# A change to a kernel

A Trainium2 kernel in raw Bass. Each change is traced through the code before it is run; then its result is given, and at the end why.

## The inputs

From the reference program:

~~~python
kernel_name = 'mk_vit_tower_postln_d1_tok_img768_r4_9e1d5a'
~~~

The reference program's inputs, by name, type and shape:

~~~text
x: float32 [16, 3, 64, 64]
L0_tok_W0: float32 [64, 48]
L0_tok_b0: float32 [64]
L0_tok_W1: float32 [64, 192]
L0_tok_b1: float32 [64]
L0_tok_W2: float32 [64, 768]
L0_tok_b2: float32 [64]
L0_tok_Wf: float32 [192, 192]
L0_tok_bf: float32 [192]
L0_tok_idx0: int32 [4096]
L0_tok_idx1: int32 [1024]
L0_tok_idx2: int32 [256]
L0_attn_Wq: float32 [192, 192]
L0_attn_Wk: float32 [192, 192]
L0_attn_Wv: float32 [192, 192]
L0_attn_Wo: float32 [192, 192]
L0_attn_Wg: float32 [192, 192]
L0_attn_lr_weight: float32 [12, 1, 192]
L0_attn_lr_bias: float32 [12, 1]
L0_attn_learnable_token_idx: float32 [16]
L0_attn_norm_weight: float32 [12, 16]
L0_attn_norm_bias: float32 [12, 16]
L0_attn_post_norm_weight: float32 [192]
L0_attn_post_norm_bias: float32 [192]
L0_attn_W1: float32 [12, 16, 64]
L0_attn_b1: float32 [12, 1, 64]
L0_attn_W2: float32 [12, 64, 16]
L0_attn_b2: float32 [12, 1, 16]
L0_ffn_w1: float32 [192, 96]
L0_ffn_b1: float32 [96]
L0_ffn_w2: float32 [96, 8]
L0_ffn_b2: float32 [8]
L0_ffn_down_w: float32 [8, 192, 256]
L0_ffn_down_b: float32 [8, 256]
L0_ffn_up_w: float32 [8, 256, 192]
L0_ffn_gamma: float32 [192]
L0_ffn_beta: float32 [192]
~~~

## The kernel

This version passes the check below. Parts that the changes do not touch are left out, as marked.

~~~python
import numpy as np
import concourse.bass as bass
from concourse import mybir
from contextlib import ExitStack
F32 = mybir.dt.float32
U32 = mybir.dt.uint32
ALU = mybir.AluOpType
ACT = mybir.ActivationFunctionType
AX = mybir.AxisListType.X
P = 128
B, T, W = 16, 256, 192
NH, D, F = 12, 16, 64
# ... lines 13 to 15 left out
NU = NS * B // BH
# ... lines 17 to 66 left out
def tokenizer(nc, A, hT, LR, ident):
# ... lines 68 to 81 left out
    with ExitStack() as ctx:
# ... lines 83 to 120 left out
        with nc.Block() as block:
            @block.sync
            def _(sp):
# ... lines 124 to 127 left out
                loads = [
# ... lines 129 to 132 left out
                    (bias01[0:EMB, :], A["b0"]), (bias01[EMB:P, :], A["b1"]), (bias2[:], A["b2"]),
# ... lines 134 to 169 left out
            def _(pe):
# ... lines 171 to 227 left out
                for i in range(NS // 2):
                    for half, (m0, m1) in enumerate(((0, P), (P, W))):
                        pb = bank_free(J_H + 3 * i + half)
                        nc.tensor.matmul(pb[0:m1 - m0, :], WfA[:, m0:m1], yA[:, 2 * i:2 * i + 2], start=True, stop=False)
                        nc.tensor.matmul(pb[0:m1 - m0, :], WfB[:, m0:m1], yB[:, 2 * i:2 * i + 2],
# ... lines 233 to 240 left out
            def _(act):
                def job(k, out, in_, func=ACT.Copy, **kw):
                    act.wait_ge(filled, k + 1)
                    nc.scalar.activation(out, in_, func, **kw).then_inc(act_emptied, 1)
                for k in range(4):
                    job(J_T1 + k, X1T[:, k // 2, (k % 2) * BANK:(k % 2 + 1) * BANK], bank[(J_T1 + k) % NBANK][0:K1, :])
                for k in range(4):
                    job(J_T2 + k, X2T[:, 2 * k:2 * k + 2, :].rearrange("p j n -> p (j n)"),
                        bank[(J_T2 + k) % NBANK][0:K2, :])
                x0 = X0T[:].rearrange("p (b t n) -> p b t n", b=B, t=2)
                for k in range(8):
                    job(J_T0 + k, x0[:, 4 * (k // 2):4 * (k // 2) + 4, k % 2, :],
                        bank[(J_T0 + k) % NBANK][0:K0, :].rearrange("p (b n) -> p b n", b=4))
                act.wait_ge(weights_loaded, 16 * 13)
                for k in range(8):
                    job(J_Y0 + k, YA[0:EMB, k * BANK:(k + 1) * BANK], bank[(J_Y0 + k) % NBANK][0:EMB, :],
                        ACT.Identity, bias=bias01[0:EMB, 0:1])
                for i in range(NS // 2):
                    if i >= 2:
                        act.wait_ge(h_stored[i % 2], 32 * (i // 2))
                    k = J_H + 3 * i
                    job(k, HA[:, i % 2, :], bank[k % NBANK][:, :])
                    job(k + 2, LE[:, i * BANK:(i + 1) * BANK], bank[(k + 2) % NBANK][0:NH, :], ACT.Exp, scale=-1.0)
            @block.vector
            def _(dve):
                dve.wait_ge(weights_loaded, 16 * 13)
                for k in range(2):
                    dve.wait_ge(filled, J_Y1 + k + 1)
                    nc.vector.tensor_scalar(Y1[EMB:P, 8 * k:8 * k + 8, 1:T1 + 1],
                                            bank[(J_Y1 + k) % NBANK][EMB:P, :].rearrange("p (b t) -> p b t", b=8),
                                            bias01[EMB:P, 0:1], None, ALU.add).then_inc(dve_emptied, 1)
                dve.wait_ge(filled, J_Y2 + 1)
                nc.vector.tensor_scalar(Y2[:, :, 1:T2 + 1],
                                        bank[J_Y2 % NBANK][0:EMB, 0:B * T2].rearrange("p (b t) -> p b t", b=B),
                                        bias2[:, 0:1], None, ALU.add).then_inc(dve_emptied, 1)
                for Y, rows, t in ((Y1, slice(EMB, P), T1), (Y2, slice(0, EMB), T2)):
                    if t == T1:
                        dve.wait_ge(dve_emptied, 3)
                    nc.vector.tensor_copy(Y[rows, :, 0:1], Y[rows, :, 1:2]).then_inc(padded, 1)
                    nc.vector.tensor_copy(Y[rows, :, t + 1:t + 2], Y[rows, :, t:t + 1]).then_inc(padded, 1)
                dve.wait_ge(padded, 4)
                nc.vector.tensor_tensor(D1[EMB:P], Y1[EMB:P, :, 1:T1 + 2], Y1[EMB:P, :, 0:T1 + 1],
                                        ALU.subtract).then_inc(padded, 1)
                nc.vector.tensor_tensor(D2[:], Y2[:, :, 1:T2 + 2], Y2[:, :, 0:T2 + 1], ALU.subtract).then_inc(padded, 1)
                dve.wait_ge(padded, 6)
                for Y, Df, rows, t, out in ((Y1, D1, slice(EMB, P), T1, YA), (Y2, D2, slice(0, EMB), T2, YB)):
                    R = T // t
                    o = out[rows, :].rearrange("p (b k r) -> p b k r", b=B, r=R)
                    for r in range(R):
                        w = (r + 0.5) / R - 0.5
                        first = 0 if w < 0 else 1
                        w = w + 1.0 if w < 0 else w
                        q = nc.vector.scalar_tensor_tensor(o[:, :, :, r], Df[rows, :, first:first + t], w,
                                                           Y[rows, :, first:first + t], ALU.mult, ALU.add)
                    q.then_inc(levels_done, 1)
                for i in range(NS // 2):
                    k = J_H + 3 * i + 1
                    if i >= 2:
                        dve.wait_ge(h_stored[i % 2], 32 * (i // 2))
                    dve.wait_ge(filled, k + 1)
                    nc.vector.tensor_copy(HB[0:WB, i % 2, :], bank[k % NBANK][0:WB, :]).then_inc(dve_emptied, 1)
                dve.wait_ge(filled, J_LR + 1)
                nc.vector.tensor_scalar(LR[:], bank[J_LR % NBANK][:, 0:NU * NH], float(D), float(D),
                                        ALU.mult, ALU.add).then_inc(lr_steps, 1)
                dve.wait_ge(lr_steps, 1)
# ... lines 306 to 315 stand in the diff
PADDED = SLOTS + [None] * (-NJ % 4)
# ... lines 317 to 325 stand in the diff
             + ["z1b0", "z1b1", "x2", "w10", "w11", "b10", "b11"])
POOL_STEPS = ["k_bd", "q_bd", "t0", "t1", "t2", "b2_copy", "zb_mask", "zb_half", "zb_quarter", "zb_fold", "out"]
DVE_OF = {"w21": "b2"}
def count_of(engine, job):
    if engine == "act":
        return ACT_STEPS.index(job) + 1
    return DVE_STEPS.index(DVE_OF.get(job, job)) + 1
def scan(nc, A, hT, attn, q_dram, LR, ident):
    with ExitStack() as ctx:
        sb = lambda name, shape: ctx.enter_context(nc.sbuf_tensor(name, shape, F32))
        two = lambda name, shape: [sb(f"{name}_{i}", shape) for i in range(2)]
        sem = lambda name: ctx.enter_context(nc.semaphore(name))
        HD, HF, HP = NH * D, NH * F, NH * P
        block_mask = sb("block_mask", [P, P])
        neg_tril = sb("neg_tril", [P, P])
        neg_last = sb("neg_last", [P, P])
        tok = sb("tok", [P, MB])
        half_last = sb("half_last", [P, 2])
        recip = sb("recip", [P, MB])
        lnw, lnb, lnw2 = sb("lnw", [P, HD]), sb("lnb", [P, HD]), sb("lnw2", [P, HD])
        WqkvA, WqkvB = sb("WqkvA", [P, 3 * W]), sb("WqkvB", [WB, 3 * W])
        w2_small = sb("w2_small", [P, NH // 2, D])
        W1s = two("W1s", [P, HF])
        b1s = two("b1s", [P, HF])
        W2s = two("W2s", [P, HP // 2])
        W2T = two("W2T", [P, HF])
        b2s = two("b2s", [P, HD])
        hA, hB = two("hA", [P, P]), two("hB", [WB, P])
        QKV = sb("QKV", [P, 3 * W])
        K_bd, Q_bd = two("K_bd", [P, HP]), sb("Q_bd", [P, HP])
        KT, QT = sb("KT", [P, HP]), two("QT", [P, HP])
        M1T, M2T = two("M1T", [P, HP]), sb("M2T", [P, HP])
        target, tt = two("target", [P, HD]), sb("tt", [P, HD])
        x, x_sq, arg, th = sb("x", [P, HF]), sb("x_sq", [P, HF]), sb("arg", [P, HF]), sb("th", [P, HF])
        tmp, dg = sb("tmp", [P, HF]), sb("dg", [P, HF])
        X2 = two("X2", [P, HF])
        X2T, XbT = two("X2Tr", [P, HF]), sb("XbT", [P, HF])
        xb, X2b = sb("xb", [P, HF]), sb("X2b", [P, HF])
        Zm, Zb, b2_copy = sb("Zm", [P, HP]), sb("Zb", [P, HP]), sb("b2_copy", [P, HD])
        z, zc, zs, xh, g = sb("z", [P, HD]), sb("zc", [P, HD]), sb("zs", [P, HD]), sb("xh", [P, HD]), sb("g", [P, HD])
        st = sb("st", [P, 8, NH])
        G2, G2bd, GT = two("G2v", [P, HD]), two("G2bd", [P, HP]), sb("GT", [P, HP])
        G1 = sb("G1v", [P, HF])
        out = two("scan_out", [P, HD])
        bank = [ctx.enter_context(nc.psum_tensor(f"scan_bank{i}", [P, BANK], F32)) for i in range(NBANK)]
        consts_loaded, consts_made, state_made = sem("consts_loaded"), sem("consts_made"), sem("state_made")
        pe_filled, act_done, dve_done, pool_done = sem("pe_filled"), sem("act_done"), sem("dve_done"), sem("pool_done")
        h_loaded = [sem("h_loaded0"), sem("h_loaded1")]
        out_stored = [sem("out_stored0"), sem("out_stored1")]
        q_stored, first_projected, first_copied = sem("q_stored"), sem("first_projected"), sem("first_copied")
        done = {"act": act_done, "dve": dve_done}
        per = {"act": len(ACT_STEPS), "dve": len(DVE_STEPS), "pool": len(POOL_STEPS), "pe": NJ}
        class Step:
            def __init__(self, i, c):
                self.i, self.c = i, c
                self.n, self.u, self.p = c % 2, (c - 1) % 2, c % 2
            def at(self, each, k, back=0):
                const = each * (self.c - back) + k
                return const if isinstance(self.i, int) else self.i * (2 * each) + const
        def bank_of(s, job):
            return bank[(s.c * NP + SLOT_OF[job]) % NBANK]
        def act_at(s, name, back=0):
            return s.at(per["act"], ACT_STEPS.index(name) + 1, back)
        def dve_at(s, name, back=0):
            return s.at(per["dve"], DVE_STEPS.index(name) + 1, back)
# ... lines 391 to 412 left out
        with nc.Block() as block:
            @block.sync
            def _(sp):
# ... lines 416 to 435 left out
                def first(s):
# ... lines 437 to 444 left out
                    sp.wait_ge(act_done, act_at(s, "proj1"))
                    store_q(slice(1, 2))
                def body(s):
                    sp.wait_ge(pe_filled, pe_at(s, "proj1", 1))
                    load_h(bass.ds(s.i * 2 + (s.c + 2), 1), s.n)
                    sp.wait_ge(act_done, act_at(s, "proj1"))
                    store_q(bass.ds(s.i * 2 + (s.c + 1), 1))
                    sp.wait_ge(pool_done, pool_at(s, "out"))
                    sp.dma_start(attn[bass.ds(s.i * 2 + (s.c - 1), 1), :, :].rearrange("u p k -> (u p) k"),
                                 out[s.p][:]).then_inc(out_stored[s.p], 16)
                def last(s):
                    sp.wait_ge(pool_done, pool_at(s, "out"))
                    sp.dma_start(attn[NU, :, :], out[s.p][:]).then_inc(out_stored[s.p], 16)
# ... lines 458 to 464 left out
            def _(pe):
# ... lines 466 to 476 left out
                def proj(s):
                    pe.wait_ge(h_loaded[1 - s.n], s.i * 32 + 32 * ((s.c + 1) // 2 + 1))
                    for k in range(2):
                        projection(free(s, f"proj{k}"), k, 1 - s.n).then_inc(pe_filled, 1)
# ... lines 481 to 485 left out
                def kq(s):
                    pe.wait_ge(pool_done, pool_at(s, "k_bd"))
                    for k in range(3):
                        transposes(s, "kqT", k, K_bd[s.n], range(4 * k, 4 * k + 4))
                    pe.wait_ge(pool_done, pool_at(s, "q_bd"))
                    for k in range(3):
                        transposes(s, "kqT", 3 + k, Q_bd, range(4 * k, 4 * k + 4))
                def w2T(s):
                    transposes(s, "w2T", 0, W2s[s.p], range(4))
                    transposes(s, "w2T", 1, W2s[s.p], range(4, 6))
                def m1(s):
                    pe.wait_ge(act_done, act_at(s, "kqT5"))
                    for k in range(3):
                        pb = free(s, f"m1{k}")
                        for m in range(4):
                            h = 4 * k + m
                            q = nc.tensor.matmul(head(pb, m, P), head(KT, h, P), head(QT[s.n], h, P), start=True, stop=True)
                        q.then_inc(pe_filled, 1)
                def z1(s):
                    if not (isinstance(s.i, int) and s.c == 0):
                        pe.wait_ge(dve_done, dve_at(s, "w11", 1))
                    by64(s, "z1", lambda o, h: nc.tensor.matmul(o, head(KT, h, P), head(W1s[s.n], h, F), start=True, stop=True))
                def by64(s, job, product):
                    for k, hs in enumerate((range(8), range(8, 12))):
                        pb = free(s, f"{job}{k}")
                        for m, h in enumerate(hs):
                            q = product(head(pb, m, F), h)
                        q.then_inc(pe_filled, 1)
                def xT(s):
                    pe.wait_ge(dve_done, dve_at(s, "x2"))
                    transposes(s, "xT", 0, X2[s.n], range(4))
                    transposes(s, "xT", 1, X2[s.n], range(4, 6))
                def xbT(s):
                    transposes(s, "xbT", 0, X2b, range(4))
                    transposes(s, "xbT", 1, X2b, range(4, 6))
                def split_jobs(s, job, product):
                    for k in range(4):
                        pb = free(s, f"{job}{k}")
                        for m, h in enumerate(SPLIT[k]):
                            q = product(head(pb, m, P), h)
                        q.then_inc(pe_filled, 1)
                def attn2(s):
                    pe.wait_ge(act_done, act_at(s, "xbT1", 1))
                    split_jobs(s, "attn", lambda o, h: nc.tensor.matmul(
                        o, head(X2T[s.p][rows_of(h)], h // 2, P), head(XbT[rows_of(h)], h // 2, P), start=True, stop=True))
                def z2b(s):
                    pe.wait_ge(dve_done, dve_at(s, "attn3"))
                    def product(o, h):
                        nc.tensor.matmul(o, head(XbT[rows_of(h)], h // 2, P), head(W2s[s.p][rows_of(h)], h // 2, P),
                                         start=True, stop=False)
                        return nc.tensor.matmul(o, head(M2T, PLACE[h], P), head(G2bd[s.p], h, P), start=False, stop=True)
                    split_jobs(s, "z2b", product)
                def w2(s):
                    for k, qs in enumerate((range(4), range(4, 6))):
                        pb = free(s, f"w2{k}")
                        for m, q2 in enumerate(qs):
                            for par in range(2):
                                h = 2 * q2 + par
                                q = nc.tensor.matmul(pb[rows_of(par), m * P:(m + 1) * P], head(X2[s.p], h, F),
                                                     head(G2bd[s.p], h, P), start=True, stop=True)
                        if k == 1:
                            q = nc.tensor.matmul(pb[:, 2 * P:2 * P + HD], neg_last[:], G2[s.p][:], start=True, stop=True)
                        q.then_inc(pe_filled, 1)
                def skip(s, a, b=None):
                    pe.wait_ge(pe_filled, s.at(NJ, SLOTS.index(a)))
                    pe.sem_inc(pe_filled, (SLOTS.index(b) if b else NJ) - SLOTS.index(a))
# ... lines 552 to 562 stand in the diff
                    skip(s, "b10")
                def body(s):
# ... lines 565 to 583 stand in the diff
                        return nc.tensor.matmul(o, head(M1T[s.u], h, P), head(G1, h, F), start=False, stop=True)
                    by64(s, "z1b", product)
                    by64(s, "w1", lambda o, h: nc.tensor.matmul(o, head(K_bd[s.u], h, P), head(G1, h, F), start=True, stop=True))
                    xT(s)
                    pe.wait_ge(act_done, act_at(s, "gelu_b"))
                    xbT(s)
                    for k, c in enumerate((slice(0, BANK), slice(BANK, HF))):
                        pb = free(s, f"b1{k}")
                        nc.tensor.matmul(pb[:, 0:c.stop - c.start], neg_last[:], G1[:, c],
                                         start=True, stop=True).then_inc(pe_filled, 1)
                def last(s):
                    attn2(s)
                    skip(s, "z20", "z2b0")
                    z2b(s)
                pe.wait_ge(consts_loaded, 16 * (14 + 2 * BH))
                pe.wait_ge(consts_made, 5)
                pe.wait_ge(state_made, 9)
                pe.wait_ge(h_loaded[0], 32)
                for k in range(2):
                    projection(bank[k], k, 0).then_inc(first_projected, 1)
                pe.wait_ge(first_copied, 3)
                steps(pe, first, body, last)
            @block.scalar
            def _(act):
                def skip(s, a, b=None):
                    act.wait_ge(act_done, s.at(per["act"], ACT_STEPS.index(a)))
                    act.sem_inc(act_done, (ACT_STEPS.index(b) if b else len(ACT_STEPS)) - ACT_STEPS.index(a))
                def evac(s, job, dst, width=BANK, **kw):
                    act.wait_ge(pe_filled, pe_at(s, job))
                    nc.scalar.activation(dst, bank_of(s, job)[:, 0:width], ACT.Copy, **kw).then_inc(act_done, 1)
                def proj(s):
                    act.wait_ge(pool_done, pool_at(s, "t2"))
                    act.wait_ge(q_stored, s.at(16, 16))
                    for k in range(2):
                        evac(s, f"proj{k}", QKV[:, k * 288:(k + 1) * 288], 288)
                def kq(s):
                    for k in range(3):
                        evac(s, f"kqT{k}", KT[:, k * BANK:(k + 1) * BANK])
                    for k in range(3):
                        evac(s, f"kqT{3 + k}", QT[s.n][:, k * BANK:(k + 1) * BANK])
                def wide(s, job, dst, **kw):
# ... lines 625 to 633 stand in the diff
                    if not (isinstance(s.i, int) and s.c == 1):
                        act.wait_ge(pool_done, pool_at(s, "zb_fold", 1))
                    for k in range(4):
                        act.wait_ge(pe_filled, pe_at(s, f"z2b{k}"))
# ... lines 638 to 654 stand in the diff
                    first_layer(s)
                    act.wait_ge(dve_done, dve_at(s, "z1b1"))
                    nc.scalar.activation(X2b[:], xb[:], ACT.Gelu_apprx_tanh).then_inc(act_done, 1)
# ... lines 658 to 663 stand in the diff
                for k in range(2):
                    act.wait_ge(first_projected, k + 1)
                    nc.scalar.activation(QKV[:, k * 288:(k + 1) * 288], bank[k][:, 0:288], ACT.Copy).then_inc(first_copied, 1)
                steps(act, first, body, last)
            @block.gpsimd
            def _(pool):
                TT = nc.gpsimd.tensor_tensor
                def skip(s, a, b=None):
                    pool.wait_ge(pool_done, s.at(per["pool"], POOL_STEPS.index(a)))
                    pool.sem_inc(pool_done, (POOL_STEPS.index(b) if b else len(POOL_STEPS)) - POOL_STEPS.index(a))
                def step(ins):
                    ins.then_inc(pool_done, 1)
                def masked(dst, src):
                    step(TT(dst[:].rearrange("p (h b d) -> p h b d", h=NH, b=BH),
                            bcast(src.rearrange("p (h d) -> p h d", h=NH), 2, BH),
                            bcast(block_mask[:].rearrange("p (b d) -> p b d", b=BH), 1, NH), ALU.mult))
                def inputs(s):
                    Q, K, V = (QKV[:, k * W:(k + 1) * W] for k in range(3))
                    masked(K_bd[s.n], K)
                    masked(Q_bd, Q)
                    step(TT(tt[:], K, V, ALU.subtract))
                    pool.wait_ge(pool_done, pool_at(s, "t0"))
                    step(TT(tt[:], tt[:], lnb[:], ALU.add))
                    pool.wait_ge(pool_done, pool_at(s, "t1"))
                    step(TT(target[s.n][:], tt[:], lnw[:], ALU.mult))
                def output(s):
                    pool.wait_ge(act_done, act_at(s, "z2b3"))
                    step(TT(Zb[:].rearrange("p (h n) -> p h n", n=P), Zb[:].rearrange("p (h n) -> p h n", n=P),
                            bcast(block_mask[:, :], 1, NH), ALU.mult))
                    by_image = Zb[:].rearrange("p (h b d) -> p h b d", h=NH, b=BH)
                    n = BH
                    for name in ("zb_mask", "zb_half", "zb_quarter"):
                        pool.wait_ge(pool_done, pool_at(s, name))
                        n //= 2
                        if n > 1:
                            step(TT(by_image[:, :, 0:n], by_image[:, :, 0:n], by_image[:, :, n:2 * n], ALU.add))
                        else:
                            step(TT(out[s.p][:].rearrange("p (h d) -> p h d", h=NH), by_image[:, :, 0], by_image[:, :, 1],
                                    ALU.add))
                    pool.wait_ge(pool_done, pool_at(s, "zb_fold"))
                    step(TT(out[s.p][:], out[s.p][:], b2_copy[:], ALU.add))
                def first(s):
                    pool.wait_ge(first_copied, 3)
                    inputs(s)
                    skip(s, "b2_copy")
                def body(s):
                    pool.wait_ge(act_done, act_at(s, "proj1", 1))
                    pool.wait_ge(pe_filled, pe_at(s, "w11", 1))
                    inputs(s)
                    step(nc.gpsimd.tensor_copy(b2_copy[:], b2s[s.p][:]))
                    pool.wait_ge(out_stored[s.p], s.i * 16 + 16)
                    output(s)
                def last(s):
                    skip(s, "k_bd", "b2_copy")
                    step(nc.gpsimd.tensor_copy(b2_copy[:], b2s[s.p][:]))
                    pool.wait_ge(out_stored[s.p], 16 * (NU // 2 + 1))
                    output(s)
                pool.wait_ge(consts_loaded, 16 * (14 + 2 * BH))
                steps(pool, first, body, last)
            @block.vector
            def _(dve):
                def skip(s, a, b=None):
                    dve.wait_ge(dve_done, s.at(per["dve"], DVE_STEPS.index(a)))
                    dve.sem_inc(dve_done, (DVE_STEPS.index(b) if b else len(DVE_STEPS)) - DVE_STEPS.index(a))
                def own(s, name):
                    dve.wait_ge(dve_done, dve_at(s, name))
                def step(ins):
                    ins.then_inc(dve_done, 1)
                V = nc.vector
                by_head = lambda ap: ap.rearrange("p (h d) -> p h d", h=NH)
                stat = lambda k: bcast(st[:, k, :], 2, D)
                def halves(s, job, emit):
                    for k, c in enumerate((slice(0, BANK), slice(BANK, HF))):
                        dve.wait_ge(pe_filled, pe_at(s, f"{job}{k}"))
                        step(emit(c, bank_of(s, f"{job}{k}")[:, 0:c.stop - c.start]))
                def attention(s, banks):
                    for k in banks:
                        dve.wait_ge(pe_filled, pe_at(s, f"attn{k}"))
                        n0 = PLACE[SPLIT[k][0]] * P
                        step(V.scalar_tensor_tensor(heads4(M2T[:, n0:n0 + len(SPLIT[k]) * P]),
                                                    split_bank(bank_of(s, f"attn{k}"), k), 1.0,
                                                    split_mask(neg_tril, k), ALU.add, ALU.mult))
                def diagonal(s, job, fold, dst, b2):
                    for k in range(4):
                        dve.wait_ge(pe_filled, pe_at(s, f"{job}{k}"))
                        step(V.tensor_tensor(split_view(Zm[:], k), split_bank(bank_of(s, f"{job}{k}"), k),
                                             split_mask(block_mask, k), ALU.mult))
                    own(s, f"{job}3")
                    step(V.tensor_reduce(z[:], Zm[:].rearrange("p (h b d) -> p h d b", h=NH, b=BH), AX, ALU.add))
# ... lines 753 to 759 stand in the diff
                    skip(s, "z1b0", "x2")
                    x2(s)
                    skip(s, "w10")
                def m1(s):
                    for k in range(3):
                        dve.wait_ge(pe_filled, pe_at(s, f"m1{k}"))
                        step(V.scalar_tensor_tensor(heads4(M1T[s.n][:, k * BANK:(k + 1) * BANK]),
                                                    heads4(bank_of(s, f"m1{k}")[:, :]), 1.0,
                                                    bcast(neg_tril[:, :], 1, 4), ALU.add, ALU.mult))
                def first_layer(s):
                    halves(s, "z1", lambda c, pb: V.tensor_tensor(x[:, c], pb, b1s[s.n][:, c], ALU.add))
                    dve.wait_ge(act_done, act_at(s, "sq"))
                    step(V.tensor_scalar(tmp[:], x_sq[:], GELU_A, 1.0, ALU.mult, ALU.add))
                    own(s, "cube")
                    step(V.tensor_tensor(arg[:], tmp[:], x[:], ALU.mult))
                def x2(s):
# ... lines 776 to 790 stand in the diff
                    own(s, "mean")
                    step(V.scalar_tensor_tensor(by_head(zc[:]), stat(0), -1.0 / D, by_head(z[:]), ALU.mult, ALU.add))
                    own(s, "center")
                    step(V.tensor_tensor(zs[:], zc[:], zc[:], ALU.mult))
                    own(s, "square")
                    step(V.tensor_reduce(st[:, 1, :], by_head(zs[:]), AX, ALU.add))
                    own(s, "var")
                    rsqrt(nc, step, lambda name: own(s, name), st[:, 2, :], st[:, 6, :], st[:, 7, :], st[:, 1, :],
                          D * EPS_INNER, "r_")
                    step(V.scalar_tensor_tensor(by_head(xh[:]), by_head(zc[:]), float(D) ** 0.5, stat(2), ALU.mult, ALU.mult))
                    own(s, "xhat")
                    step(V.tensor_tensor(zs[:], xh[:], lnw2[:], ALU.mult))
                    own(s, "gxh0")
                    dve.wait_ge(pool_done, pool_at(s, "t2", 1))
                    step(V.tensor_tensor(g[:], zs[:], target[s.u][:], ALU.add))
                    own(s, "gxh")
                    step(V.tensor_reduce(st[:, 3, :], by_head(g[:]), AX, ALU.add))
                    step(V.tensor_tensor(zs[:], g[:], xh[:], ALU.mult))
                    own(s, "gx_xh")
                    step(V.tensor_reduce(st[:, 4, :], by_head(zs[:]), AX, ALU.add))
                    unit = s.i * (2 * NH) + (s.c - 1) * NH
                    step(V.scalar_tensor_tensor(st[:, 5, :], st[:, 2, :], float(D) ** 0.5, LR[:, bass.ds(unit, NH)],
                                                ALU.mult, ALU.mult))
                    halves(s, "w2", lambda c, pb: V.scalar_tensor_tensor(
                        W2s[s.p][:, c], pb, half_last[:, 0:1], W2s[s.p][:, c], ALU.mult, ALU.add))
                    dve.wait_ge(pool_done, pool_at(s, "b2_copy"))
                    step(V.tensor_tensor(b2s[s.p][:], bank_of(s, "w21")[:, 2 * P:2 * P + HD], b2s[s.p][:], ALU.add))
                    own(s, "lr_rstd")
                    step(V.tensor_tensor(by_head(zc[:]), by_head(xh[:]), stat(4), ALU.mult))
                    step(V.scalar_tensor_tensor(by_head(g[:]), stat(3), -1.0 / D, by_head(g[:]), ALU.mult, ALU.add))
                    own(s, "sub1")
                    step(V.scalar_tensor_tensor(g[:], zc[:], -1.0 / D, g[:], ALU.mult, ALU.add))
                    own(s, "sub2")
                    step(V.tensor_tensor(by_head(G2[s.u][:]), by_head(g[:]), stat(5), ALU.mult))
                    own(s, "g2")
                    step(V.tensor_tensor(G2bd[s.u][:].rearrange("p (h b d) -> p h b d", h=NH, b=BH),
                                         bcast(by_head(G2[s.u][:]), 2, BH),
                                         bcast(block_mask[:].rearrange("p (b d) -> p b d", b=BH), 1, NH), ALU.mult))
                    m1(s)
                    halves(s, "gx", lambda c, pb: V.scalar_tensor_tensor(G1[:, c], pb, 0.5, dg[:, c], ALU.mult, ALU.mult))
                    first_layer(s)
                    dve.wait_ge(act_done, act_at(s, "gelu_b", 1))
                    halves(s, "z1b", lambda c, pb: V.tensor_tensor(xb[:, c], pb, b1s[s.u][:, c], ALU.add))
                    x2(s)
                    halves(s, "w1", lambda c, pb: V.scalar_tensor_tensor(
# ... lines 836 to 844 stand in the diff
                def make(ins, wait=True):
                    ins.then_inc(consts_made, 1)
                    made[0] += 1
                    if wait:
                        dve.wait_ge(consts_made, made[0])
                make(V.tensor_tensor(tok[:], tok[:], recip[:], ALU.add))
                make(V.tensor_scalar(tok[:], tok[:], 0.0, None, ALU.max))
                make(V.scalar_tensor_tensor(neg_tril[:].rearrange("p (b k) -> p b k", b=BH),
                                            neg_tril[:].rearrange("p (b k) -> p b k", b=BH), -1.0,
                                            bcast(tok[:, :], 1, BH), ALU.mult, ALU.mult))
                make(V.tensor_scalar(half_last[:, 0:1], tok[:, MB - 1:MB], -0.5, None, ALU.mult))
                make(V.tensor_scalar(half_last[:, 1:2], tok[:, MB - 1:MB], -1.0, None, ALU.mult))
                V.tensor_scalar(neg_last[:], block_mask[:], half_last[:, 1:2], None, ALU.mult).then_inc(state_made, 1)
                for k in range(2):
                    V.tensor_copy(W2s[k][:].rearrange("p (q b d) -> p q b d", q=NH // 2, b=BH),
                                  bcast(w2_small[:], 2, BH)).then_inc(state_made, 1)
                V.tensor_tensor(lnw2[:], lnw[:], lnw[:], ALU.mult).then_inc(state_made, 1)
                for t in (X2T[1], xb, X2[1], G2bd[1], G2[1]):
                    V.memset(t[:], 0.0).then_inc(state_made, 1)
                dve.wait_ge(state_made, 9)
                steps(dve, first, body, last)
GU = 4
NG = NU // GU
def ln_steps(tag):
    return ([f"{tag}bn{j}" for j in range(GU)] + [f"{tag}{x}" for x in ("sum", "diff", "m2", "between", "var")] + rsqrt_steps(tag) + [f"{tag}shift"]
            + [f"{tag}norm{j}" for j in range(GU)])
HEADS = ["i_mean", "i_center", "i_var"] + rsqrt_steps("i_", True)
NORMED = ln_steps("o_") + ["weight", "bias"]
FINAL = ln_steps("h_")
TWO = ["0", "1"]
GPOOL = ["query_beta", "gate_weight", "gate_bias", "xhat", "scale", "attention"]
MDVE = ([f"y{e}_{j}" for e in range(E) for j in range(GU)] + ln_steps("m_")
        + ["gamma", "beta", "residual"] + ln_steps("f_"))
MPE = []
for _e in range(E + 1):
    if _e < E:
        MPE += [f"z{2 * _e}", f"z{2 * _e + 1}"]
    if _e > 0:
        MPE += [f"y{_e - 1}_0", f"y{_e - 1}_1"]
MACT = [f"z{c}" for c in range(EC)]
class Group:
    def __init__(self, i, c):
        self.i, self.c, self.par = i, c, c % 2
    def loads(self, each):
        return self.i * (16 * each) + 16 * each * (self.c // 2 + 1)
    def at(self, names, name, back=0):
        each = len(names)
        return self.i * (2 * each) + each * (self.c + 1 - back) + names.index(name) + 1
    def row(self, n, first=0):
        return bass.ds(self.i * (2 * GU * n) + (self.c * GU * n + first), GU * n)
def groups(eng, body):
    with eng.Fori(0, NG // 2) as i:
        body(Group(i, 0))
        body(Group(i, 1))
def staggered(eng, *parts):
    def round_(group, k=None):
        for delay, do in parts:
            if k is None or 0 <= k - delay < NG:
                do(group(delay))
    for k in (0, 1):
        round_(lambda delay: Group(0, k - delay), k)
    with eng.Fori(0, NG // 2 - 1) as i:
        for c in range(2):
            round_(lambda delay: Group(i, c + 2 - delay))
    for k in (NG, NG + 1):
        round_(lambda delay: Group(0, k - delay), k)
# ... lines 911 to 930 left out
def attention_out(nc, A, hT, attn, q_dram, h2_dram, H2TA, H2TB, ident):
    with ExitStack() as ctx:
# ... lines 933 to 940 left out
        sq, ist = sb("sq3", [P, GU, W]), two("ist", [P, 5, GU * NH])
# ... lines 942 to 959 left out
        with nc.Block() as block:
            @block.sync
            def _(sp):
                def load_rows(s, ahead):
                    r = s.i * (2 * GU) + (s.c + ahead) * GU
                    for dst, src in ((O[s.par], attn[bass.ds(r + 1, GU), :, :].rearrange("u p k -> p u k")),
# ... lines 966 to 1039 left out
            def _(act):
# ... lines 1041 to 1045 left out
                def square(s):
                    act.wait_ge(heads_done, s.at(HEADS, "i_center"))
                    nc.scalar.activation(sq[:], O[s.par][:], ACT.Square).then_inc(square_done, 1)
# ... lines 1049 to 1085 left out
            def _(dve):
# ... lines 1087 to 1100 left out
                def deviation(s):
# ... lines 1102 to 1105 left out
                    step(V.tensor_reduce(st[:, 1, :], heads(sq), AX, ALU.add))
# ... lines 1107 to 1109 left out
                def norm_and_gate(s):
                    step = lambda ins: ins.then_inc(normed_done, 1)
                    own = lambda name: dve.wait_ge(normed_done, s.at(NORMED, name))
                    dve.wait_ge(pool_done, s.at(GPOOL, "attention"))
# ... lines 1114 to 1319 left out
def build(nc, A, out):
    dram = lambda name, shape: nc.dram_tensor(name, shape, F32, kind="Internal").ap()
    hT = dram("hT", (NU + SPARE, W, P))
    attn = dram("attn", (NU + 1, P, W))
    q_dram = dram("q", (NU + 2, P, W))
    h2_dram = dram("h2", (NU, P, W))
    with ExitStack() as ctx:
        ident = ctx.enter_context(nc.sbuf_tensor("ident_sb", [P, P], F32))
        with nc.sbuf_tensor("LR", [P, NU * NH], F32) as LR:
            tokenizer(nc, A, hT, LR, ident)
            scan(nc, A, hT, attn, q_dram, LR, ident)
        H2TA = ctx.enter_context(nc.sbuf_tensor("H2TA", [P, NU * P], F32))
        H2TB = ctx.enter_context(nc.sbuf_tensor("H2TB", [WB + 1, NU * P], F32))
        attention_out(nc, A, hT, attn, q_dram, h2_dram, H2TA, H2TB, ident)
        experts(nc, A, out, h2_dram, H2TA, H2TB)
def layouts(v):
# ... lines 1336 to 1350 left out
    a["ab1"], a["ab2"] = t("b1").reshape(1, NH * F), t("b2").reshape(1, NH * D)
# ... lines 1352 to 1354 left out
    a["fw1"], a["fb1"], a["fw2"], a["fb2"] = f("w1"), f("b1").reshape(1, W // 2), f("w2"), f("b2").reshape(1, E)
# ... lines 1356 to 1377 left out
~~~

## The check

Each version is built for the chip and then run in the instruction-level simulator with its race detector on. The run must end, and the outputs must be finite and agree with the reference within bounds. A version can fail by a data race, a semaphore race, a deadlock, NaN or inf, wrong values, a read of memory that it has not written, or a refusal by the build. The simulator fills memory that was never written with NaN and refuses most reads of bytes that still belong to an earlier tile.

## Change 1, to the kernel above

~~~diff
--- before.py
+++ after.py
@@ -306,10 +306,9 @@
                 nc.vector.reciprocal(LR[:], LR[:]).then_inc(lr_steps, 1)
                 dve.wait_ge(lr_steps, 2)
 SPARE = 3
-JOBS = [("attn", 4, "dve"), ("z2", 4, "dve"), ("z2b", 4, "act"), ("w2", 2, "dve"),
-        ("kqT", 6, "act"), ("w2T", 2, "act"), ("m1", 3, "dve"), ("gT", 3, "act"), ("gx", 2, "dve"), ("z1", 2, "dve"),
-        ("proj", 2, "act"), ("z1b", 2, "dve"), ("w1", 2, "dve"),
-        ("xT", 2, "act"), ("xbT", 2, "act"), ("b1", 2, "dve")]
+JOBS = [("attn", 4, "dve"), ("z2", 4, "dve"), ("kqT", 6, "act"), ("z2b", 4, "act"), ("w2", 2, "dve"), ("m1", 3, "dve"),
+        ("w2T", 2, "act"), ("gT", 3, "act"), ("proj", 2, "act"), ("gx", 2, "dve"), ("z1", 2, "dve"),
+        ("z1b", 2, "dve"), ("w1", 2, "dve"), ("xT", 2, "act"), ("xbT", 2, "act"), ("b1", 2, "dve")]
 SLOTS = [f"{n}{i}" for n, k, _ in JOBS for i in range(k)]
 READER = {f"{n}{i}": r for n, k, r in JOBS for i in range(k)}
 NJ = len(SLOTS)
@@ -317,9 +316,9 @@
 NP = len(PADDED)
 SLOT_OF = {s: i for i, s in enumerate(PADDED) if s}
 PREV = previous_jobs([READER[s] if s else None for s in PADDED])
-ACT_STEPS = (["z2b0", "z2b1", "z2b2", "z2b3"] + [f"kqT{i}" for i in range(6)]
-             + ["w2T0", "w2T1", "gT0", "gT1", "gT2", "sq", "proj0", "proj1", "tanh", "gelu_b", "xT0", "xT1", "xbT0", "xbT1"])
-DVE_STEPS = (["da", "db", "dc", "attn0", "attn1", "dgelu", "attn2", "attn3"]
+ACT_STEPS = ([f"kqT{i}" for i in range(6)] + ["z2b0", "z2b1", "z2b2", "z2b3"]
+             + ["w2T0", "w2T1", "gT0", "gT1", "gT2", "proj0", "proj1", "sq", "tanh", "gelu_b", "xT0", "xT1", "xbT0", "xbT1"])
+DVE_STEPS = (["attn0", "attn1", "da", "attn2", "attn3", "db", "dc", "dgelu"]
              + ["z20", "z21", "z22", "z23", "z2_fold", "z2_bias", "mean", "center", "square", "var"] + rsqrt_steps("r_")
              + ["xhat", "gxh0", "gxh", "s1", "gx_xh", "s2", "lr_rstd", "w20", "w21", "b2", "s2_xh", "sub1", "sub2", "g2", "g2_bd"]
              + ["m10", "m11", "m12", "gx0", "gx1", "z10", "z11", "cube", "arg"]
@@ -552,11 +551,13 @@
                 def first(s):
                     skip(s, "attn0", "kqT0")
                     kq(s)
+                    skip(s, "z2b0", "m10")
+                    m1(s)
                     w2T(s)
-                    m1(s)
-                    skip(s, "gT0", "z10")
+                    skip(s, "gT0", "proj0")
+                    proj(s)
+                    skip(s, "gx0", "z10")
                     z1(s)
-                    proj(s)
                     skip(s, "z1b0", "xT0")
                     xT(s)
                     xbT(s)
@@ -565,19 +566,19 @@
                     attn2(s)
                     split_jobs(s, "z2", lambda o, h: nc.tensor.matmul(
                         o, head(X2T[s.u][rows_of(h)], h // 2, P), head(W2s[s.u][rows_of(h)], h // 2, P), start=True, stop=True))
+                    kq(s)
                     z2b(s)
                     w2(s)
-                    kq(s)
+                    m1(s)
                     pe.wait_ge(dve_done, dve_at(s, "w21"))
                     w2T(s)
-                    m1(s)
                     pe.wait_ge(dve_done, dve_at(s, "g2_bd"))
                     for k in range(3):
                         transposes(s, "gT", k, G2bd[s.u], range(4 * k, 4 * k + 4))
+                    proj(s)
                     pe.wait_ge(act_done, act_at(s, "gT2"))
                     by64(s, "gx", lambda o, h: nc.tensor.matmul(o, head(GT, h, P), head(W2T[s.u], h, F), start=True, stop=True))
                     z1(s)
-                    proj(s)
                     pe.wait_ge(dve_done, dve_at(s, "gx1"))
                     def product(o, h):
                         nc.tensor.matmul(o, head(QT[s.u], h, P), head(W1s[s.u], h, F), start=True, stop=False)
@@ -625,9 +626,9 @@
                     evac(s, f"{job}0", dst[:, 0:BANK], **kw)
                     evac(s, f"{job}1", dst[:, BANK:HF], HF - BANK, **kw)
                 def first_layer(s):
+                    proj(s)
                     act.wait_ge(dve_done, dve_at(s, "z11"))
                     nc.scalar.activation(x_sq[:], x[:], ACT.Square).then_inc(act_done, 1)
-                    proj(s)
                     act.wait_ge(dve_done, dve_at(s, "arg"))
                     nc.scalar.activation(th[:], arg[:], ACT.Tanh, scale=GELU_C).then_inc(act_done, 1)
                 def z2b(s):
@@ -638,17 +639,17 @@
                         nc.scalar.activation(split_view(Zb[:], k), split_bank(bank_of(s, f"z2b{k}"), k),
                                              ACT.Copy).then_inc(act_done, 1)
                 def first(s):
-                    skip(s, "z2b0", "kqT0")
                     kq(s)
+                    skip(s, "z2b0", "w2T0")
                     wide(s, "w2T", W2T[s.p])
-                    skip(s, "gT0", "sq")
+                    skip(s, "gT0", "proj0")
                     first_layer(s)
                     skip(s, "gelu_b", "xT0")
                     wide(s, "xT", X2T[s.n], scale=0.5)
                     wide(s, "xbT", XbT)
                 def body(s):
+                    kq(s)
                     z2b(s)
-                    kq(s)
                     wide(s, "w2T", W2T[s.p])
                     for k in range(3):
                         evac(s, f"gT{k}", GT[:, k * BANK:(k + 1) * BANK])
@@ -658,6 +659,7 @@
                     wide(s, "xT", X2T[s.n], scale=0.5)
                     wide(s, "xbT", XbT)
                 def last(s):
+                    skip(s, "kqT0", "z2b0")
                     z2b(s)
                 act.wait_ge(state_made, 9)
                 nc.scalar.activation(X2b[:], xb[:], ACT.Gelu_apprx_tanh).then_inc(first_copied, 1)
@@ -753,7 +755,7 @@
                     own(s, fold)
                     step(V.tensor_tensor(dst, z[:], b2[:], ALU.add))
                 def first(s):
-                    skip(s, "da", "m10")
+                    skip(s, "attn0", "m10")
                     m1(s)
                     skip(s, "gx0", "z10")
                     first_layer(s)
@@ -776,15 +778,15 @@
                     dve.wait_ge(act_done, act_at(s, "tanh"))
                     step(V.scalar_tensor_tensor(X2[s.n][:], th[:], 1.0, x[:], ALU.add, ALU.mult))
                 def body(s):
+                    attention(s, (0, 1))
                     step(V.tensor_scalar(tmp[:], x_sq[:], GELU_D, GELU_C, ALU.mult, ALU.add))
+                    attention(s, (2, 3))
                     own(s, "da")
                     step(V.scalar_tensor_tensor(tmp[:], th[:], 1.0, tmp[:], ALU.subtract, ALU.mult))
                     own(s, "db")
                     step(V.tensor_tensor(tmp[:], tmp[:], X2[s.u][:], ALU.mult))
-                    attention(s, (0, 1))
                     own(s, "dc")
                     step(V.scalar_tensor_tensor(dg[:], th[:], 1.0, tmp[:], ALU.add, ALU.subtract))
-                    attention(s, (2, 3))
                     diagonal(s, "z2", "z2_fold", z[:], b2s[s.u])
                     own(s, "z2_bias")
                     step(V.tensor_reduce(st[:, 0, :], by_head(z[:]), AX, ALU.add))
@@ -836,9 +838,8 @@
                         W1s[s.u][:, c], pb, half_last[:, 1:2], W1s[s.u][:, c], ALU.mult, ALU.add))
                     halves(s, "b1", lambda c, pb: V.tensor_tensor(b1s[s.u][:, c], pb, b1s[s.u][:, c], ALU.add))
                 def last(s):
-                    skip(s, "da", "attn0")
                     attention(s, (0, 1))
-                    skip(s, "dgelu", "attn2")
+                    skip(s, "da", "attn2")
                     attention(s, (2, 3))
                 dve.wait_ge(consts_loaded, 16 * (14 + 2 * BH))
                 made = [0]
~~~

### Trace

1. The diff, hunk by hunk.
 - `JOBS`: kqT moves before z2b; m1 before w2T; proj before gx. This changes bank numbers and the `pe_filled` counts.
 - `ACT_STEPS`: kqT first, proj before sq. `DVE_STEPS`: attn0, attn1, da, attn2, attn3, db, dc, dgelu.
 - PE `first`: new skips, m1 earlier, proj before z1. PE `body`: kq before z2b, m1 before the w21 wait, proj before gx.
 - ACT `first_layer`, `first`, `body`: the same reorder over KT, QT, QKV, x_sq. ACT `last`: adds a skip from kqT0 to z2b0.
 - DVE `first`: skip starts at attn0. DVE `body`: da, db, dc, dgelu move among the attention steps (tmp, dg, M2T). DVE `last`: one skip removed, one changed from "dgelu" to "da".

2. Slot arithmetic. New slots: attn 0-3, z2 4-7, kqT 8-13, z2b 14-17, w2 18-19, m1 20-22, w2T 23-24, gT 25-27, proj 28-29, gx 30-31, z1 32-33, z1b 34-35, w1 36-37, xT 38-39, xbT 40-41, b1 42-43. So NJ = 44 and `-NJ % 4` is 0, giving NP = 44. The old total is also 44.

3. Number of banks. Each is `[P, BANK]` fp32; `BANK` cuts a 768-wide HF and holds four 128-wide heads, so it is 512 columns, 2 KiB. The Trainium skill's PSUM page gives 8 banks of 2 KiB, so NBANK is at most 8. A loop trip covers two steps with static banks, so 88 must be a multiple of NBANK: 8, 4, 2 or 1. With 4, the old z2b (slots 8-11) would follow z2 (4-7) in its banks, and in the old `last` DVE never counts z2. With 8 the old z2b follows attn 0-3, which DVE does count. NBANK = 8 fits.

4. PE `first`. `skip(s, "attn0", "kqT0")` adds 8; kq reaches 14; skip z2b0 to m10 adds 6, reaching 20; m1 reaches 23; w2T 25; skip gT0 to proj0 adds 3, reaching 28; proj 30; skip gx0 to z10 adds 2, reaching 32; z1 34; skip to xT0 adds 4, reaching 38. The order matches SLOTS.

5. ACT counts: kqT 0-5, z2b 6-9, w2T 10-11, gT 12-14, proj 15-16, sq 17, tanh 18, gelu_b 19, xT 20-21, xbT 22-23; still 24. `first`: kq 6, skip to 10, w2T to 12, skip to 15, proj and sq and tanh to 19, skip to 20, then 24. Correct.

6. Does the earlier kq on ACT overwrite KT or QT while PE still reads them? KT is read by m1 and z1 of the previous step, QT[s.n] by its z1b. The evacuation waits on `pe_at(s, "kqT0")`, after all of those on PE. The skill's TensorE page says matmuls complete in program order. Closed.

7. Does proj before sq on ACT overwrite QKV early? `act.wait_ge(pool_done, pool_at(s, "t2"))` covers the Pool readers, and `q_stored` covers the DMA. Both waits stay inside proj. On PE, proj reads h[1 - s.n] behind its own h_loaded wait. Closed.

8. DVE reorder. `own(s, "da")` now waits for the third increment of the step, issued after attn0 and attn1; db is behind it. dc waits on db, dgelu on dc. da writes tmp after the previous arg read, which the tanh wait ordered. M2T is rewritten only after `pe_filled` shows attn of this step, so the previous z2b has ended. Closed.

9. Body, banks with distance 8. kqT0-3 follow attn0-3 (DVE); kqT4-5 follow z20-21; z2b0-1 follow z22-23 (DVE); z2b2-3 follow kqT0-1 (ACT); w2 follows kqT2-3; m10-11 follow kqT4-5; m12 follows z2b0; w2T follows z2b1-2; gT0 follows z2b3; gT1-2 follow w20 and b2; proj follows m10-11; gx follows m12 and w2T0; z1 follows w2T1 and gT0; z1b follows gT1-2; w1 follows proj. DVE reaches m1 after g2_bd, for which PE already waited before gT. No cycle in the middle steps.

10. The final step. PE: `attn2(s)` fills 0-3, `skip(s, "z20", "z2b0")` raises `pe_filled` from 4 to 14, then z2b calls `split_jobs`, whose `pb = free(s, f"{job}{k}")` asks for slot 14's bank. ACT: `skip(s, "kqT0", "z2b0")` adds 6, so the waits on kqT0-1 for slots 16-17 are met.

11. What of slots 14 and 15 in that step? The jobs 8 slots before are 6 and 7: z22 and z23, reader "dve". In `DVE_STEPS`, attn0 is 0, attn3 is 4, dgelu 7, z20 8, z22 10, z23 11. `count_of("dve", "z22")` is 11 and for z23 it is 12, relative to the step base.

12. Which increments does DVE supply in `last`? `attention(s, (0, 1))` gives 2, `skip(s, "da", "attn2")` gives 1, `attention(s, (2, 3))` gives 2. The total is base + 5, and nothing follows. PE waits for base + 11. No other engine increments `dve_done`. In the old layout, z2b0's bank claim needed attn0 only, and DVE's last increments sufficed.

13. Could the wait be absent? The bodies of `free` and `previous_jobs` are left out. The printed parts show PREV built once from the reader list, and count_of giving an engine count per job, with w21 mapped to b2. Every other skip serves to make such counts true for jobs not run; ACT's new `last` skip does exactly that for kqT. No printed line treats the final step separately. If the wait stands, z2b0 is never issued; ACT waits on `pe_at(s, "z2b0")`, Pool on act z2b3, and SP on pool out.

14. Weighing. The reordered data accesses close in steps 6 to 8 and the body has no cycle. The one fault is in `last`: the bank claim of z2b0 needs a DVE count that stops six short, on every schedule. The forecast is a hang at the end of the scan, with reservation only for the unseen body of `free`.

Verdict before the run: it deadlocks (chance of passing: 8 in 100).

### Result

The version deadlocked.

~~~text
DeadlockException: Deadlock detected!
simulate(): machine quiescent with 49 timeline(s) still parked — deadlock:
  core 0 I-1832: parked on SemWait { wait: SyncWait { sync_type: semaphore, id: 119, ant_name: Some("dve_done"), wait_mode: sem_ge_imm, wait_value: Some(2024), wait_reg: None }, receive_overhead_ns: 29 }
  core 0 I-2136: parked on SemWait { wait: SyncWait { sync_type: semaphore, id: 117, ant_name: Some("pe_filled"), wait_mode: sem_ge_imm, wait_value: Some(1467), wait_reg: None }, receive_overhead_ns: 8 }
[cut]
~~~

## Trying a fix

Steps 11 and 12 found it: with 61 DVE steps, 2024 is 33 * 61 + 11, z22's count; 1467 is 33 * 44 + 15, z2b0's fill. DVE `last` stops at 2018. A skip after `attention(s, (2, 3))` must supply seven counts, through z23.

~~~diff
--- before.py
+++ after.py
@@ -842,4 +842,5 @@
                     skip(s, "da", "attn2")
                     attention(s, (2, 3))
+                    skip(s, "db", "z2_fold")
                 dve.wait_ge(consts_loaded, 16 * (14 + 2 * BH))
                 made = [0]
~~~

The skip waits for base + 5 and raises `dve_done` to base + 12, which covers z22 and z23. Their banks were last used by b10 and b11, already read by DVE. For z2b2 and z2b3, PE's wait on attn3 orders DVE's reads of attn0 and attn1 before the banks are reused. The added increment follows the counts already waited for. A race in the reordered body that the hang hid is the remaining risk, and a small one. Chance of passing: 93 in 100.

The patched version passed the check.

The run confirms that `dve_done` had stopped short in `last` and that no second fault showed there; the patched version was not run on a chip. The patch cures the fault and keeps every reordered line. The added skip waits only for increments that DVE itself has already issued. The figure of 61 DVE steps rests on the left-out `rsqrt_steps`, which a total of 61 needs to be 12 long.

## Why change 1 failed

The rule comes from the code: `dve_at` and `count_of` turn a step name into its position in `DVE_STEPS`. An engine that runs only part of a step must therefore still raise its counter at least to the highest count that is awaited in that step.

In the passing kernel z2b stood in slots 8 to 11, eight after attn, and DVE counted every attn in `last`. A chip would hang too: no instruction supplies the missing increments.

The trace in hindsight. The forecast was right, and by the real cause. Steps 11 and 12 decided it, and both hold.

Step 13 rested on the left-out bodies of `free` and `previous_jobs`, and step 3 inferred NBANK = 8. The deadlock bears out both: the wait is emitted in the final step, at the count that distance 8 gives. The patched version passes with the DVE counts added and nothing else changed, which also supports the trace's finding that the reordered accesses of steps 6 to 8 are safe.

To carry over. When jobs are reordered in a shared bank rotation counted by step position, recompute for the partial first and last steps which skipped job each claim now names, and check that its reader engine raises its counter that far.
